# A change to a kernel

A Trainium2 kernel in raw Bass. Each change is traced through the code before it is run; then its result is given, and at the end why.

## The inputs

The reference program's inputs, by name, type and shape:

~~~text
x: float32 [3125, 256]
src: int32 [103125]
dst: int32 [103125]
edge_attr_2: float32 [103125, 2]
edge_type_16: int32 [103125]
L0_gnn_W_forward: float32 [64, 256]
L0_gnn_W_reverse: float32 [64, 256]
L0_gnn_attn_forward: float32 [1, 4, 64]
L1_gnn_W_self: float32 [256, 256]
L1_gnn_W_neigh: float32 [256, 256]
L2_gnn_Wf: float32 [16, 256, 256]
L2_gnn_Wb: float32 [16, 256, 256]
L2_gnn_loop_weight: float32 [256, 256]
L2_gnn_forward_bias: float32 [256]
L2_gnn_backward_bias: float32 [256]
L2_gnn_self_bias: float32 [256]
L3_gnn_W_P_w: float32 [256, 128]
L3_gnn_W_P_b: float32 [128]
L3_gnn_W_pos: float32 [1, 128]
L3_gnn_q1: float32 [128, 128]
L3_gnn_k1: float32 [128, 128]
L3_gnn_v1: float32 [128, 128]
L3_gnn_ln1_s: float32 [128]
L3_gnn_ln1_b: float32 [128]
L3_gnn_q2: float32 [128, 128]
L3_gnn_k2: float32 [128, 128]
L3_gnn_v2: float32 [128, 128]
L3_gnn_ln2_s: float32 [128]
L3_gnn_ln2_b: float32 [128]
L3_gnn_inv_w: float32 [128, 256]
L3_gnn_inv_b: float32 [256]
~~~

## The kernel

This version passes the check below. Parts that the changes do not touch are left out, as marked.

~~~python
import struct
from contextlib import ExitStack
import concourse.bass as bass
from concourse import mybir
def gnn_program(nc, x, src, dst, src_real, etype, attr, wf, wr, wft, wrt, attnt, w_self, w_neigh, rel_f, rel_b, loop_w,
                bias_f, bias_b, bias_self, wp, wp_b, w_pos, q1, k1, v1, ln1_s, ln1_b, q2, k2, v2, ln2_s, ln2_b,
                inv_w, inv_b, out, layers=4):
    f32, i32 = mybir.dt.float32, mybir.dt.int32
    ALU, ACT, AX = mybir.AluOpType, mybir.ActivationFunctionType, mybir.AxisListType
    P = 128
    N, C = 3125, 256
    NP = x.shape[0]
    NB = NP // P
# ... lines 14 to 16 left out
    G = 4
# ... lines 18 to 31 left out
    CHUNK = 4
# ... lines 33 to 43 left out
    with ctx:
        def sb(name, shape, dt=f32):
            return ctx.enter_context(nc.sbuf_tensor(name, shape, dt))
        def dram(name, shape):
            return nc.dram_tensor(name, shape, f32).ap()
        sems = {}
        def sem(name):
            if name not in sems:
                sems[name] = ctx.enter_context(nc.semaphore(name))
            return sems[name]
        def after(eng, name, value):
            if not (isinstance(value, int) and value <= 0):
                eng.wait_ge(sem(name), value)
        def groups(eng, body):
            for n in range(NG):
                body(n, n % R)
        PAIRS = RELS // 2
        def groups_beside(eng, body, unit):
            assert NG == PAIRS * (NB + 1)
            for i in range(NB + 1):
                for j in range(PAIRS):
                    body(i * PAIRS + j, j % R)
                    if i > 0:
                        unit(i - 1, j)
        x_sb = sb("x_sb", [P, NB * C])
        slots_d = sb("slots_d", [P, TP * KD])
        slots_s = sb("slots_s", [P, TP * KS])
        block_d = sb("block_d", [1, T], i32)
        block_s = sb("block_s", [1, T], i32)
        rows = sb("rows", [P, R * G, 264])
        onehot = sb("onehot", [P, R, G, P])
        msg = sb("msg", [P, R * G * 264])
        acc = sb("acc", [P, 6600])
        big1 = sb("big1", [P, NB * C])
        big2 = sb("big2", [P, NB * C])
        wring = sb("wring", [P, 2, 2, 512])
        xs = sb("xs", [P, 5, 256])
        xts = sb("xts", [P, 5, 256])
        bias = sb("bias", [P, 2, 256])
        iota_i = sb("iota_i", [P, P], i32)
        iota = sb("iota", [P, P])
        ident = sb("ident", [P, P])
        ones = sb("ones", [P, P])
        tri = sb("tri", [P, P])
        cnt = sb("cnt", [P, 32])
        base = sb("base", [P, 32])
        tiles_i = sb("tiles_i", [P, 32], i32)
        tiles_f = sb("tiles_f", [P, 32])
        incl = sb("incl", [P, 32])
        tend = sb("tend", [P, 4])
        tend_i = sb("tend_i", [P, 1], i32)
        small = sb("small", [P, 3 * 104])
        top8 = sb("top8", [P, 4, 8])
        cnt_c = sb("cnt_c", [P, 32])
        cnt_s = sb("cnt_s", [P, 32])
        tab_c = sb("tab_c", [P, 32])
        tab_s = sb("tab_s", [P, 32])
        unsorted = sb("unsorted", [1, 4], i32)
        in_order = sb("in_order", [1, 4])
        again = sb("again", [1, 4], i32)
        att = sb("att", [P, 3, G * H3])
        max0 = sb("max0", [P, R * G * HEADS])
        moments = sb("moments", [P, NB * 11])
        cols = sb("cols", [P, 8])
        ps = ctx.enter_context(nc.psum_tensor("ps", [P, 8, 512], f32))
        recs_d = dram("recs_d", [OFF + P * TP, KD])
        TRASH_C = T * P
        TRASH_S = TRASH_C + NCH * P * CHUNK
        codes = dram("codes", [(TRASH_S + NSG * P) // CHUNK, CHUNK])
        table0 = dram("table0", [NP, 2 * ROW0])
        table1 = dram("table1", [NP, C])
        table2f = dram("table2f", [RELS * NP, C])
        table2b = dram("table2b", [RELS * NP, C])
# ... lines 117 to 123 stand in the diff
        sd3_i = sd_i.rearrange("p (t w) -> p t w", w=KD)
        ss3_i = ss_i.rearrange("p (t w) -> p t w", w=KS)
        ss3 = slots_s[:, :].rearrange("p (t w) -> p t w", w=KS)
        key_i = acc[:, 0:EC].bitcast(i32)
        kb_i = acc[:, EC:2 * EC].bitcast(i32)
        other_i = acc[:, 3 * EC:4 * EC].bitcast(i32)
        etype_i = acc[:, 4 * EC:5 * EC].bitcast(i32)
        prod = acc[:, 5 * EC:6 * EC]
        ms0 = big2[:, 0:R * G * ROW0].rearrange("p (r g w) -> p r g w", r=R, g=G)
        lin0 = big2[:, R * G * ROW0:2 * R * G * ROW0].rearrange("p (r g w) -> p r g w", r=R, g=G)
        MS0 = 2 * R * G * ROW0
        scratch_gd = [acc[:, i * EC:(i + 1) * EC] for i in (2, 3, 4, 6)]
        attr_sb = rows[:, :, :].rearrange("p a b -> p (a b)")[:, 0:2 * EC]
        rec_d = big2[:, 0:EC * KD]
        row_d = big2[:, EC * KD:EC * (KD + 1)].bitcast(i32)
        OWN = EC * (KS + 1)
        tile_block = big1[:, OWN:OWN + T]
        tile_first = big1[0:1, OWN + T:OWN + 2 * T].bitcast(i32)
        iota_t_i = big1[0:32, OWN + 2 * T:OWN + 3 * T].bitcast(i32)
        tile_ge = big1[0:32, OWN + 2 * T:OWN + 3 * T]
        node_sc = big1[:, OWN + 3 * T:OWN + 3 * T + NB * 2 * HEADS].rearrange("p (b w a) -> p b w a", w=2, a=HEADS)
        iota_t = slots_s[0:32, 0:T]
        sc0 = att[:, :, :].rearrange("p a b -> p (a b)")[:, 0:R * G * HEADS].rearrange("p (r w) -> p r w", r=R)
        low = small[:, 236:240]
        ranges = small[:, 240:244]
        shift = small[:, 244:248]
        under = small[:, 248:252]
        eps0 = small[:, 252:256]
        raw0 = small[:, 272:272 + G * HEADS]
        first_src = small[:, 296:297].bitcast(i32)
        first_attr = small[:, 297:299]
        next_i = small[0:P - 1, 300:301].bitcast(i32)
        next_f = small[0:P - 1, 301:302]
        falls = small[:, 302:304]
        msgA = msg[:, :].rearrange("p (r g w) -> p r g w", r=R, g=G)
        res3 = msg[:, 0:R * G * W3].rearrange("p (r g w) -> p r g w", r=R, g=G)
        oneT = msg[:, R * G * W3:R * G * (W3 + P)].rearrange("p (r g w) -> p r g w", r=R, g=G)
        qk3 = big1[:, 0:R * G * D].rearrange("p (r g w) -> p r g w", r=R, g=G)
        rows4 = rows[:, :, :].rearrange("p (r g) w -> p r g w", g=G)
        emb = big2[:, 0:NB * D]
        q_sb = big2[:, NB * D:2 * NB * D]
        tab1 = acc[:, 0:5 * 512]
        tab = big2[:, NB * D:NB * D + 5 * 512]
        tab0 = msg[:, 0:NB * 2 * ROW0]
        xt_all = big1[:, :].rearrange("p (k n) -> p k n", k=2)
        rel_res = [big2[:, i * 512:(i + 1) * 512] for i in range(12)] + [msg[:, i * 512:(i + 1) * 512] for i in range(4)]
        pb_ring = msg[:, 4 * 512:8 * 512].rearrange("p (s w) -> p s w", s=4)
        src_i, dst_i, et_i, part_i = [big2[:, i * EC:(i + 1) * EC].bitcast(i32) for i in range(4)]
        left = big2[:, 4 * EC:4 * EC + SW]
        sort_end = 4 * EC + SW
        def chunk_column(i):
            return big2[:, i * NCH:(i + 1) * NCH]
        head_i, last_i = chunk_column(0).bitcast(i32), chunk_column(1).bitcast(i32)
        pure, mixed, bin_c, upto, look_c, pos_c, junk_c = [chunk_column(i) for i in range(2, 9)]
        single_i = big2[:, 9 * NCH:9 * NCH + NSG].bitcast(i32)
        bin_s, look_s, pos_s, junk_s = [big2[:, 9 * NCH + i * NSG:9 * NCH + (i + 1) * NSG] for i in range(1, 5)]
        eq_c = big1[:, 0:NB * NCH].rearrange("p (s c) -> p s c", s=NB)
        eq_s = big2[:, 9 * NCH + 5 * NSG:9 * NCH + (5 + NB) * NSG].rearrange("p (s c) -> p s c", s=NB)
        ge_s = big2[0:32, 9 * NCH + (5 + NB) * NSG:9 * NCH + (5 + NB) * NSG + T]
        KEPT = 5 * 512
        kept = msg[:, KEPT:KEPT + SORTED]
        singles = msg[:, KEPT + SORTED:KEPT + SORTED + NSG]
        to_c = msg[:, KEPT + SORTED + NSG:KEPT + SORTED + NSG + NCH].bitcast(i32)
        to_s = msg[:, KEPT + SORTED + NSG + NCH:KEPT + SORTED + 2 * NSG + NCH].bitcast(i32)
        codes_t = xs[:, :, :].rearrange("p a b -> p (a b)")[:, 0:-(-T // P) * P].rearrange("p (k n) -> p k n", n=P)
        decoded = [onehot[:, :, :, :].rearrange("p r g n -> p (r g n)")[:, i * T:(i + 1) * T].bitcast(i32) for i in range(2)]
        decoded.append(xts[:, 1:5, :].rearrange("p a b -> p (a b)")[:, 0:T].bitcast(i32))
        WP, WP_POS, LN1_S, LN1_B, LN2_S, LN2_B, EPS5, EPS6 = [cols[:, i:i + 1] for i in range(8)]
        w_loop, loop_bias = xs[:, 0:2, :], xs[0:1, 2, :]
        w_p = wring[:, 0, :, 0:D]
        w_qkv = {"e3a": wring[:, 1, 0, 0:3 * D], "e3b": wring[:, 1, 1, 0:3 * D]}
        w_inv = wring[:, 0, 0, D:D + C]
        inv_bias = wring[:, 0, 1, D:D + C]
        ln1_scale, ln1_bias = bias[:, 0, 0:D], bias[:, 0, D:2 * D]
        ln_cols = {"e3a": (LN1_S, LN1_B), "e3b": (LN2_S, LN2_B)}
        projtab = big2[:, 0:2 * 5 * 512].rearrange("p (s j w) -> p s j w", s=2, j=5)
        def bc(ap, shape):
            return ap.to_broadcast(shape)
# ... lines 202 to 208 stand in the diff
        def of(s, name):
            return name + "_again" if s == AGAIN else name
        def gathered(s, n, h):
            return 16 * G * (NG // R) * turn[s] + (16 * G // R) * (n - h) + 16 * G
        def gather_loop(pool, s, table, width, slots, words, word, free):
            for n in range(NG):
                h = n % R
                free(n, h)
                pool.nop(nofuse=True)
                for k in range(G):
                    j = h * G + k
                    at = (n * G + k) * words + word
                    nc.gpsimd.indirect_dma_start(
                        out=rows[:, j, 0:width], out_offset=None, in_=table[:, :],
                        in_offset=bass.IndirectOffsetOnAxis(ap=slots[:, at:at + 1], axis=0),
                    ).then_inc(sem(of(s, f"rows_ready{h}")), 16)
        def rows_summed(pool, s):
            return lambda n, h: after(pool, "group_sum", summed(s, n - R) if n >= R else 0)
        def rows_scored(pool, s):
            def free(n, h):
                if s == "e0":
                    after(pool, f"records_loaded{h}", (16 * G // R) * (n - h) + 16 * G)
                after(pool, of(s, "e0_ms"), n - R + 1)
            return free
        def rows_weighted(pool, s):
            return lambda n, h: after(pool, "att_res", NG * ATTENTIONS.index(s) + n - R + 1 if n >= R else 0)
        def one_hot(dve, s, slots, words, n, h):
            loc = slots[:, bass.ds(n * (G * words), G * words)].rearrange("p (t w) -> p t w", w=words)[:, :, 2:3]
            nc.vector.tensor_tensor(onehot[:, h, :, :], bc(here[s].unsqueeze(1), [P, G, P]),
                                    bc(loc, [P, G, P]), ALU.is_equal).then_inc(sem(of(s, "tile_onehot")), 1)
        def tile_blocks(block, n, engine):
            _, numbers = nc.values_load_multi_w_load_instructions(
                block[0:1, bass.ds(n * G, G)], engines=(engine,), min_val=0, max_val=NB - 1,
                skip_runtime_bounds_check_because="a count of blocks, cut off at NB - 1 when it was made")
            return numbers
        def summed(s, n):
            return sums0[s] + SUMS[s] * (n + 1)
        def sum_of(s, n, k, width):
            if s in ("e0", AGAIN):
# ... lines 248 to 256 stand in the diff
            def add(k):
                b = of_tile[k]
                if k % sums == 0:
                    after(dve, of(s, "group_sum"), sums0[s] + SUMS[s] * n + k // sums + 1)
                if before is None:
                    dve.drain()
                else:
                    before(k)
                added = nc.vector.tensor_tensor(acc[:, bass.ds(b * width, width)], acc[:, bass.ds(b * width, width)],
                                                sum_of(s, n, k, width), ALU.add)
                if k % adds == adds - 1:
                    added.then_inc(sem(of(s, "group_added")), 1)
                return added
            return add
        def add_group(dve, s, block, n, width):
            add = adder(dve, s, block, n, width)
            for k in range(G):
                add(k)
        def sum_group(pe, s, n, h, width, rhs):
# ... lines 276 to 282 stand in the diff
                last = nc.tensor.matmul(sum_of(s, n, k, width), onehot[:, h, k, :], rhs(k), start=True, stop=True)
                if k % sums == sums - 1:
                    last.then_inc(sem(of(s, "group_sum")), 1)
        def sum_pe(pe, s, width, loop=groups):
            def body(n, h):
                after(pe, "tile_onehot", onehots0[s] + n + 1)
                after(pe, f"rows_ready{h}", gathered(s, n, h))
                sum_group(pe, s, n, h, width, lambda k: rows[:, h * G + k, 0:width])
            loop(pe, body)
        AHEAD = 2
        def next_one_hot(dve, s, slots, words, n):
            if n < NG:
                after(dve, "group_sum", summed(s, n - R) if n >= R else 0)
                one_hot(dve, s, slots, words, n, n % R)
        def sum_dve(dve, s, slots, words, block, width, loop=groups):
            for n in range(AHEAD):
                next_one_hot(dve, s, slots, words, n)
            def body(n, h):
                next_one_hot(dve, s, slots, words, n + AHEAD)
                add_group(dve, s, block, n, width)
            loop(dve, body)
        DENSE = {"d0": (x_sb, 256, 2 * ROW0), "d1": (x_sb, 256, 512)}
        first = {s: NB * n for n, s in enumerate(DENSE)}
        def blocks(eng, body):
            body(0)
            with eng.Fori(1, NB // 5) as it:
                body(it)
        def dense_act(act, s):
            src_sb, width, _ = DENSE[s]
            def stage_block(it, j):
                nc.scalar.activation(xs[:, j, 0:width], src_sb[:, bass.ds((5 * it + j) * width, width)],
                                     ACT.Copy).then_inc(sem("block_xs"), 1)
            def body(it, more=True):
                for j in range(5):
                    after(act, "block_out", first[s] + 5 * it + j - 4)
                    after(act, "block_tr", first[s] + 5 * it + j + 1)
                    nc.scalar.activation(xts[:, j, 0:width], ps[:, j % 2, 0:width], ACT.Copy)\
                        .then_inc(sem("block_xt"), 1)
                    if more:
                        stage_block(it + 1, j)
                if s == "d0":
                    for j in range(5):
                        after(act, "block_out", first[s] + 5 * it + j + 1)
                        nc.scalar.activation(
                            node_sc[:, bass.ds(5 * it + j, 1), :, :].rearrange("p b w a -> p (b w) a"),
                            ps[:, 2 + j, 0:2 * ROW0].rearrange("p (w c) -> p w c", w=2)[:, :, F0:ROW0], ACT.Copy)\
                            .then_inc(sem("d0_sc"), 1)
                        nc.scalar.activation(tab0[:, bass.ds((5 * it + j) * (2 * ROW0), 2 * ROW0)], ps[:, 2 + j, 0:2 * ROW0],
                                             ACT.Copy).then_inc(sem("block_ev"), 1)
            after(act, "block_tr", first[s])
            for j in range(5):
                stage_block(0, j)
            body(0)
            with act.Fori(1, NB // 5 - 1) as it:
                body(it)
            body(NB // 5 - 1, more=False)
        def dense_pe(pe, s, weights):
            _, width, wide = DENSE[s]
            kin = width // P
            def product(it, j):
                after(pe, "block_xt", first[s] + 5 * it + j + 1)
                after(pe, "block_ev", first[s] + 5 * it + j - 4)
                for k in range(kin):
                    last = nc.tensor.matmul(ps[:, 2 + j, 0:wide], xts[:, j, k * P:(k + 1) * P],
                                            weights[:, k, 0:wide], start=(k == 0), stop=(k == kin - 1))
                last.then_inc(sem("block_out"), 1)
            def body(it):
                for j in range(5):
                    after(pe, "block_xs", first[s] + 5 * it + j + 1)
                    after(pe, "block_xt", first[s] + 5 * it + j - (1 if j else 0))
                    for k in range(kin):
                        last = nc.tensor.transpose(ps[:, j % 2, k * P:(k + 1) * P], xs[:, j, k * P:(k + 1) * P],
# ... lines 355 to 360 left out
        def table_store(sp, s, table, width, tab, whole):
            def body(it):
                after(sp, "block_ev", first[s] + 5 * it + 5)
                rows_of = tab[:, bass.ds(it * (5 * width), 5 * width)] if whole else tab[:, 0:5 * width]
                sp.dma_start(table[bass.ds(it * (5 * P), 5 * P), :].rearrange("(j p) w -> p j w", p=P),
                             rows_of.rearrange("p (j w) -> p j w", w=width)).then_inc(sem("table_stored"), 16)
            blocks(sp, body)
        TABLE_STORED = {s: 16 * (NB // 5) * (n + 1) for n, s in enumerate(["d0", "t2", "t3"])}
        TOP_STORED = [16 * len(range(h, NB // 5, 2)) for h in range(2)]
        W_LOADED = {"d0": 16 * 7, "d1": 16 * (7 + 4), "t2": 16 * (7 + 4 + 2 + 6 + 1 + 3 + 6)}
# ... lines 371 to 383 left out
        def count_bin(dve, b):
# ... lines 385 to 387 left out
            nc.vector.tensor_scalar(mask, kbf, iota[:, b:b + 1], 0.0, ALU.is_equal, ALU.add,
                                    accum_out=cnt[:, b:b + 1]).then_inc(sem("gd_count"), 1)
        def rank_bin(dve, b, steps):
            kbf, mask, scan, rank = scratch_gd
            nc.vector.tensor_scalar(mask, kbf, iota[:, bass.ds(b, 1)], 0.0, ALU.is_equal, ALU.add,
# ... lines 393 to 401 left out
        def whole_tiles(dve, tot, width, ti, tf, link):
            p = tot.shape[0]
            link(nc.vector.tensor_scalar(tf[0:p, 0:width], tot, float(P - 1), None, ALU.add))
            link(nc.vector.tensor_copy(ti[0:p, 0:width], tf[0:p, 0:width]))
            link(nc.vector.tensor_scalar(ti[0:p, 0:width], ti[0:p, 0:width], 7, None, ALU.logical_shift_right))
            link(nc.vector.tensor_copy(tf[0:p, 0:width], ti[0:p, 0:width]))
# ... lines 408 to 487 left out
        def count_codes(dve, bins, eq, counts, width, link):
            link(nc.vector.tensor_tensor(eq, bc(iota[:, 0:NB].unsqueeze(2), [P, NB, width]),
                                         bc(bins.unsqueeze(1), [P, NB, width]), ALU.is_equal))
# ... lines 491 to 509 left out
        def code_rows(dve, bins, eq, table, before, look, pos, junk, to, width, link):
            link(nc.vector.tensor_tensor(eq, eq, bc(table[:, 0:NB].unsqueeze(2), [P, NB, width]), ALU.mult))
# ... lines 512 to 545 left out
        def place_codes(pool):
            single_rows = codes.rearrange("r (w a) -> (r w) a", a=1)
            for i in range(NCH + NSG):
# ... lines 549 to 551 left out
                if i < NCH:
                    rows_out, at, what = codes, to_c[:, i:i + 1], kept[:, i * CHUNK:(i + 1) * CHUNK]
                else:
                    j = i - NCH
                    rows_out, at, what = single_rows, to_s[:, j:j + 1], singles[:, j:j + 1]
                nc.gpsimd.indirect_dma_start(
                    out=rows_out[:, :], out_offset=bass.IndirectOffsetOnAxis(ap=at, axis=0), in_=what, in_offset=None,
# ... lines 559 to 611 left out
        def e0_dve(dve, s):
# ... lines 613 to 619 left out
            def step(n, h):
# ... lines 621 to 645 left out
                heres = bc(iota[:, :].unsqueeze(1), [P, G, P])
# ... lines 647 to 653 left out
            def finish():
# ... lines 655 to 657 left out
                dve.wait_ge(sem(of(s, "group_added")), NG)
# ... lines 659 to 663 left out
        STRETCH = {"t2": 0, "t3": 1, "t4": 2}
        NORMED = {"t0": 0, "t1": 1, "t2": 2, "t3": 3, "t4": 4, "t5": 0}
        def tr(s, name):
            return ("t5_" if s == "t5" else "t_") + name
        def per_norm(s, value):
            return NB * NORMED[s] + value
        def per_block(s, value):
            return NB * STRETCH[s] + value
# ... lines 672 to 683 left out
        def link(ins):
            nc.vector.wait_ge(sem("vector"), done(ins))
# ... lines 686 to 744 left out
        def top_rows_pe(pe):
            def turn(m):
# ... lines 747 to 759 left out
            for m in range(NB + 1):
                if m < NB:
                    turn(m)
# ... lines 763 to 769 left out
        MOMENTS = {"t0": moments_in(moments), "t1": moments_in(moments), "t2": moments_in(moments), "t3": moments_in(moments), "t4": moments_in(moments), "t5": moments_in(big1)}
# ... lines 771 to 807 left out
        def kv_act(act, s, m):
            after(act, tr(s, "kv"), per_block(s, m + 1))
            nc.scalar.activation(kv_of(m), ps[:, KV_BANK[m % 2], 0:2 * D], ACT.Copy).then_inc(sem(tr(s, "tabled")), 1)
        def project_pe(pe, s, m, weights):
            after(pe, tr(s, "embt"), per_block(s, m + 1))
            after(pe, tr(s, "q_out"), per_block(s, m - 1))
            nc.tensor.matmul(ps[:, Q_BANK[m % 2], 0:D], embt_of(m), weights[:, 0:D], start=True, stop=True)\
                .then_inc(sem(tr(s, "q")), 1)
            after(pe, tr(s, "tabled"), per_block(s, m - 1))
# ... lines 817 to 820 left out
            pool.memset(acc[:, 0:NB * W3], 0.0).then_inc(sem("acc_zero"), 1)
# ... lines 822 to 875 left out
        def relate_pe(pe):
            def turn(m):
# ... lines 878 to 883 left out
            for s in range(STEPS2):
                if s in SLOT2:
                    turn(SLOT2[s])
# ... lines 887 to 913 left out
        def enter_dve(dve):
# ... lines 915 to 920 left out
            def take(m):
                after(dve, tr("t2", "q"), per_block("t2", m + 1))
                nc.vector.tensor_copy(both[:, :, m, :], ps[:, Q_BANK[m % 2], 0:2 * D].rearrange("p (h d) -> p h d", h=2))\
                    .then_inc(sem(tr("t2", "q_out")), 1)
            def biased(c):
                after(dve, tr("t2", "x_t"), per_block("t2", 5 * c + 5))
                part = x_sb[:, 5 * c * C:(5 * c + 5) * C].rearrange("p (b w) -> p b w", w=C)
                done(nc.vector.tensor_tensor(part, part, bc(inv_bias.unsqueeze(1), [P, 5, C]), ALU.add))
            for s in range(STEPS2):
# ... lines 930 to 932 left out
                if 0 <= s - 1 < NB:
                    after(dve, "t2_x", s)
                    stats[s - 1] = stats_block("t2", s - 1, x_of(s - 1))
                if 0 <= s - 2 < NB:
                    mean_block(dve, "t2", s - 2, stats[s - 2])
                if s - 3 in LASTS:
                    scale_chunk(dve, "t2", LASTS[s - 3])
# ... lines 940 to 943 left out
        def enter_act(act):
            def turned(m):
                after(act, tr("t2", "x_t"), per_block("t2", m + 1))
                after(act, "t2_p", m - 4)
                nc.scalar.activation(xts[:, m % 5, :], ps[:, XT_BANK[m % 2], 0:C], ACT.Copy).then_inc(sem("t2_xt"), 1)
            def embedded(m):
                after(act, "t2_p", m + 1)
                after(act, tr("t2", "kv"), per_block("t2", m - 4))
                nc.scalar.activation(embt_of(m), ps[:, ET_BANK[m % 2], 0:P], ACT.Identity, bias=WP)\
                    .then_inc(sem(tr("t2", "embt")), 1)
            for s in range(STEPS2):
                if s - 2 in LASTS:
                    root_chunk(act, "t2", LASTS[s - 2], EPS5)
                if s in SLOT2:
                    norm_block(act, "t2", SLOT2[s], x_of(SLOT2[s]), x_of(SLOT2[s]))
# ... lines 959 to 962 left out
                if s - 3 in SLOT2:
                    kv_act(act, "t2", SLOT2[s - 3])
        def enter_pe(pe):
            def turn(m):
                after(pe, tr("t2", "normed"), per_norm("t2", m + 1))
# ... lines 968 to 970 left out
                last.then_inc(sem(tr("t2", "x_t")), 1)
            def embed(m):
                after(pe, "t2_xt", m + 1)
                after(pe, tr("t2", "embt"), per_block("t2", m - 1))
# ... lines 975 to 977 left out
            def project(m):
                after(pe, tr("t2", "embt"), per_block("t2", m + 1))
                after(pe, tr("t2", "q_out"), per_block("t2", m - 1))
                nc.tensor.transpose(ps[:, Q_BANK[m % 2], 0:D], embt_of(m), ident[:, :])
                nc.tensor.matmul(ps[:, Q_BANK[m % 2], D:2 * D], embt_of(m), w_qkv["e3a"][:, 0:D], start=True, stop=True)\
                    .then_inc(sem(tr("t2", "q")), 1)
                after(pe, tr("t2", "tabled"), per_block("t2", m - 1))
                nc.tensor.matmul(ps[:, KV_BANK[m % 2], 0:2 * D], embt_of(m), w_qkv["e3a"][:, D:3 * D], start=True, stop=True)\
                    .then_inc(sem(tr("t2", "kv")), 1)
            for s in range(STEPS2):
                if s in SLOT2:
                    turn(SLOT2[s])
# ... lines 990 to 1007 left out
        def between_dve(dve):
            s = "t3"
            def take(m):
                after(dve, tr(s, "q"), per_block(s, m + 1))
                nc.vector.tensor_copy(q_of(m), ps[:, Q_BANK[m % 2], 0:D]).then_inc(sem(tr(s, "q_out")), 1)
            def scaled(c):
                part = emb3[:, 5 * c:5 * c + 5, :]
                after(dve, tr(s, "x_t"), per_block(s, 5 * c + 5))
# ... lines 1016 to 1034 left out
        def between_act(act):
            s = "t3"
            def embedded(m):
                after(act, tr(s, "x_t"), per_block(s, m + 1))
                after(act, tr(s, "kv"), per_block(s, m - 4))
# ... lines 1040 to 1050 left out
        def turn_emb(pe, s, m):
            after(pe, tr(s, "normed"), per_norm(s, m + 1))
            after(pe, tr(s, "embt"), per_block(s, m - 1))
            nc.tensor.transpose(ps[:, XT_BANK[m % 2], 0:P], emb_of(m), ident[:, :]).then_inc(sem(tr(s, "x_t")), 1)
        def between_pe(pe):
            for n in range(STEPS3):
                if n in SLOT3:
                    turn_emb(pe, "t3", SLOT3[n])
                if n - 1 in SLOT3:
                    project_pe(pe, "t3", SLOT3[n - 1], w_qkv["e3b"])
# ... lines 1061 to 1084 left out
        def leave_act(act):
            s = "t4"
            def embedded(m):
                after(act, tr(s, "x_t"), per_block(s, m + 1))
# ... lines 1089 to 1112 left out
        def leave_pe(pe):
            def result(m):
                after(pe, tr("t4", "embt"), per_block("t4", m + 1))
                after(pe, "t5_x", m - 3)
                nc.tensor.matmul(ps[:, Y_BANK[m % 4], 0:C], ident[:, :], x_of(m), start=True, stop=False)
                nc.tensor.matmul(ps[:, Y_BANK[m % 4], 0:C], embt_of(m), w_inv, start=False, stop=True)\
                    .then_inc(sem("t5_y"), 1)
            for n in range(STEPS3):
                if n in SLOT3:
                    turn_emb(pe, "t4", SLOT3[n])
                if n - 1 in SLOT3:
                    result(SLOT3[n - 1])
        ATTENTIONS = ["e3a", "e3b"]
        def att_groups(eng, step):
            for n in range(R):
                step(n, n, NG - n)
            for n0 in range(R, NG - R, R):
                for h in range(R):
                    step(n0 + h, h, NG)
            for n in range(NG - R, NG):
                step(n, n % R, NG - n)
        def att_act(act, s):
            start = NG * ATTENTIONS.index(s)
            def transposed(n, h):
                after(act, "att_tr", start + n + 1)
                nc.scalar.activation(oneT[:, h, :, :], ps[:, h % 2, :].rearrange("p (g e) -> p g e", g=G), ACT.Copy)\
                    .then_inc(sem("att_oneT"), 1)
            def exponents(n, h):
                after(act, "att_att", start + n + 1)
                after(act, "group_sum", summed(s, n - R) if not isinstance(n, int) or n >= R else 0)
                nc.scalar.activation(res3[:, h, :, D:W3], att[:, 1 + h % 2, :].rearrange("p (g a) -> p g a", a=H3),
                                     ACT.Exp).then_inc(sem("att_p"), 1)
            def step(n, h, left):
                exponents(n, h)
                if left > 2:
                    transposed(n + 2, (h + 2) % R)
            transposed(0, 0)
            transposed(1, 1)
            att_groups(act, step)
        def att_pe(pe, s):
            start = NG * ATTENTIONS.index(s)
            def transposes(n, h):
                after(pe, "tile_onehot", onehots0[s] + n + 1)
                after(pe, "att_oneT", start + n - 1)
                for k in range(G):
                    last = nc.tensor.transpose(ps[:, h % 2, k * P:(k + 1) * P], onehot[:, h, k, :], ident[:, :])
                last.then_inc(sem("att_tr"), 1)
            def queries(n, h):
                after(pe, "att_oneT", start + n + 1)
                after(pe, "att_qk", start + n - 1)
                of_tile = tile_blocks(block_s, n, mybir.EngineType.PE)
                for k in range(G):
                    b = of_tile[k]
                    last = nc.tensor.matmul(ps[:, 2 + h % 2, k * D:(k + 1) * D], oneT[:, h, k, :],
                                            q_sb[:, bass.ds(b * D, D)], start=True, stop=True)
                last.then_inc(sem("att_q"), 1)
            def sums(n, h):
                after(pe, "att_res", start + n + 1)
                sum_group(pe, s, n, h, W3, lambda k: res3[:, h, k, :])
            def step(n, h, left):
                if not isinstance(n, int) or n > 1:
                    sums(n - 2, (h - 2) % R)
                if left > 1:
                    queries(n + 1, (h + 1) % R)
                if left > 2:
                    transposes(n + 2, (h + 2) % R)
            transposes(0, 0)
            transposes(1, 1)
            queries(0, 0)
            att_groups(pe, step)
            sums(NG - 2, (NG - 2) % R)
            sums(NG - 1, (NG - 1) % R)
        def att_dve(dve, s):
# ... lines 1186 to 1192 stand in the diff
                    after(dve, "att_added", 2 * (start + n - 2) + (k + 1) // 2 - 4 * ATTENTIONS.index(s))
            def add_one(add, k):
                added = add(k)
                if added is not None and k in (0, 2):
                    added.then_inc(sem("att_added"), 1)
            def step(n, h, left):
                older = not isinstance(n, int) or n > 1
                add = adder(dve, s, block_s, n - 2, W3, lambda k: one_before(n, k)) if older else lambda k: None
                after(dve, "att_q", start + n + 1)
                after(dve, f"rows_ready{h}", gathered(s, n, h))
                nc.vector.tensor_tensor(qk3[:, h, :, :], ps[:, 2 + h % 2, :].rearrange("p (g d) -> p g d", d=D),
                                        rows4[:, h, :, 0:D], ALU.mult).then_inc(sem("att_qk"), 1)
                add_one(add, 0)
                dve.wait_ge(sem("att_qk"), start + n + 1)
                nc.vector.tensor_reduce(att[:, 0, :], qk3[:, h, :, :].rearrange("p g (a d) -> p (g a) d", d=HD),
                                        AX.X, ALU.add).then_inc(sem("att_red"), 1)
                add_one(add, 1)
                dve.wait_ge(sem("att_red"), start + n + 1)
                after(dve, "att_p", start + n - 1)
                nc.vector.tensor_scalar(att[:, 1 + h % 2, :], att[:, 0, :], 10.0, -10.0, ALU.min, ALU.max)\
                    .then_inc(sem("att_att"), 1)
                if left > 2:
                    after(dve, "group_sum", summed(s, n + 2 - R) if n + 2 >= R else 0)
                    one_hot(dve, s, slots_s, KS, n + 2, (h + 2) % R)
                add_one(add, 2)
                if not isinstance(n, int) or n > 0:
                    weighted(n - 1, (h - 1) % R)
                add_one(add, 3)
            def weighted(n, h):
                after(dve, "att_p", start + n + 1)
                nc.vector.tensor_tensor(
# ... lines 1224 to 1229 stand in the diff
            weighted(NG - 1, (NG - 1) % R)
            add_group(dve, s, block_s, NG - 2, W3)
            add_group(dve, s, block_s, NG - 1, W3)
        block_ = ctx.enter_context(nc.Block())
        @block_.sync
        def _(sp):
            def edges(a):
                return a.rearrange("(p f) -> p f", p=P)
            def weight(dst_ap, src_ap, name):
                sp.dma_start(dst_ap, src_ap).then_inc(sem(name), 16)
            weight(key_i, edges(dst), "gd_loaded")
            with nc.allow_non_contiguous_dma(reason="one word a partition, once"):
                weight(next_i, edges(dst)[1:P, 0:1], "gd_loaded")
            weight(other_i, edges(src_real), "gd_loaded")
            weight(etype_i, edges(etype), "gd_loaded")
            weight(attr_sb, attr.rearrange("(p f) w -> p (f w)", p=P), "gd_loaded")
            weight(first_src, src_real.rearrange("(a n) -> a n", a=1)[0:1, 0:1].partition_broadcast(P), "first_edge")
            weight(first_attr, attr[0:1, :].partition_broadcast(P), "first_edge")
            weight(x3, x.rearrange("(b p) c -> p b c", p=P), "x_loaded")
            for k in range(2):
                weight(wring[:, 0, k, 0:F0], wft[k * P:(k + 1) * P, :], "w_loaded")
                weight(wring[:, 0, k, ROW0:ROW0 + F0], wrt[k * P:(k + 1) * P, :], "w_loaded")
            weight(wring[0:F0, 1, 0, 0:C], wf, "w_loaded")
            weight(wring[0:F0, 1, 0, C:2 * C], wr, "w_loaded")
            weight(wring[0:F0, 1, 1, 0:HEADS], attnt, "w_loaded")
            sp.wait_ge(sem("fill"), 2)
            weight(codes.rearrange("r w -> (r w)")[0:T * P].rearrange("(p t) -> p t", p=P), slots_s[:, 0:T], "gs_filled")
            sp.wait_ge(sem("fill_edge"), 1)
            weight(recs_d[OFF:OFF + P * TP, :].rearrange("(p t) w -> p (t w)", p=P), slots_d[:, :], "gd_filled")
            weight(recs_d[EP:OFF, :].rearrange("(p t) w -> p (t w)", p=P), slots_d[:, 0:(OFF - EP) // P * KD], "gd_filled")
            sp.wait_ge(sem("gd_records"), 1)
            weight(recs_d[0:EP, :].rearrange("(p f) w -> p (f w)", p=P), rec_d, "gd_recorded")
            table_store(sp, "d0", table0, 2 * ROW0, tab0, True)
            for k in range(2):
                weight(wring[:, 0, k, 0:C], w_self[k * P:(k + 1) * P, :], "w_loaded")
                weight(wring[:, 0, k, C:2 * C], w_neigh[k * P:(k + 1) * P, :], "w_loaded")
            sp.wait_ge(sem("gd_filled"), 32)
            sp.wait_ge(sem("gd_recorded"), 16)
            sp.wait_ge(sem("gd_scattered"), 1)
            def records_load(n, h):
                after(sp, f"records_loaded{h}", (16 * G // R) * (n - h))
                _, starts = nc.values_load_multi_w_load_instructions(
                    tile_first[0:1, bass.ds(n * G, G)], engines=(mybir.EngineType.SP,), min_val=0, max_val=OFF + (T - 1) * P,
                    skip_runtime_bounds_check_because="128 * tile, less what blocks before fell short, or OFF more")
                for k in range(G):
                    sp.dma_start(slots_d[:, bass.ds((n * G + k) * KD, KD)], recs_d[bass.ds(starts[k], P), :])\
                        .then_inc(sem(f"records_loaded{h}"), 16)
            groups(sp, records_load)
            if layers > 1:
                sp.wait_ge(sem("e0_done"), 1)
                weight(src_i, edges(src), "gs_loaded")
                weight(dst_i, edges(dst), "gs_loaded")
                weight(et_i, edges(etype), "gs_loaded")
                for c in range(NB // 5):
                    after(sp, "block_ev", first["d1"] + 5 * c + 5)
                    sp.dma_start(table1[5 * c * P:(5 * c + 5) * P, :].rearrange("(j p) w -> p j w", p=P),
                                 tab1[:, c % 2 * 5 * C:(c % 2 + 1) * 5 * C].rearrange("p (j w) -> p j w", w=C))\
                        .then_inc(sem(f"top_stored{c % 2}"), 16)
            if layers > 2:
                weight(bias[:, 1, :], bias_f.rearrange("(a n) -> a n", a=1).partition_broadcast(P), "pf_bias")
                rk = rel_f.rearrange("r (k p) c -> r k p c", p=P)
                def w_load(q, s):
                    for k in range(2):
                        for r in range(2):
                            sp.dma_start(wring[:, s, k, r * C:(r + 1) * C],
                                         rk[bass.ds(q * 2 + r, 1), k, :, :].rearrange("a p c -> p (a c)"))\
                                .then_inc(sem(f"pf_w{s}"), 16)
                w_load(0, 0)
                w_load(1, 1)
                def pairs(q, s, more):
                    for g in range(NB // 5):
                        after(sp, "pf_ev", NB * q + 5 * g + 5)
# ... lines 1302 to 1339 left out
            if layers > 3:
# ... lines 1341 to 1347 left out
                for s, qkv in (("e3a", (q1, k1, v1)), ("e3b", (q2, k2, v2))):
# ... lines 1349 to 1356 left out
                def table_rows(s, table):
                    for c in range(NB // 5):
                        after(sp, tr(s, "tabled"), per_block(s, 5 * c + 5))
# ... lines 1360 to 1362 left out
                table_rows("t2", table3[0])
                table_rows("t3", table3[1])
# ... lines 1365 to 1373 left out
        def _(pool):
            pool.iota(iota_i[:, :], [[1, P]], base=0, channel_multiplier=0).then_inc(sem("iota"), 1)
            pool.iota(iota_t_i, [[1, T]], base=0, channel_multiplier=0).then_inc(sem("iota"), 1)
# ... lines 1377 to 1403 left out
            if layers > 1:
                pool.wait_ge(sem("e0_done"), 1)
                pool.iota(to_c, [[P, NCH]], base=TRASH_C // CHUNK, channel_multiplier=1).then_inc(sem("gs_trash"), 1)
                pool.iota(to_s, [[P, NSG]], base=TRASH_S, channel_multiplier=1).then_inc(sem("gs_trash"), 1)
                for h in range(2):
                    pool.wait_ge(sem(f"top_stored{h}"), TOP_STORED[h])
                gather_loop(pool, "e1", table1, C, sd_i, KD, 0, rows_summed(pool, "e1"))
# ... lines 1411 to 1414 left out
            if layers > 2:
                for s in range(2):
                    pool.wait_ge(sem(f"pf_stored{s}"), 32 * PAIRS * (NB // 5) // 2)
                gather_loop(pool, "e2f", table2f, C, sd_i, KD, 1, rows_summed(pool, "e2f"))
# ... lines 1419 to 1421 left out
                gather_loop(pool, "e2b", table2b, C, ss_i, KS, 1, rows_summed(pool, "e2b"))
            if layers > 3:
                clear_sums(pool, "t2_x")
                pool.wait_ge(sem("table_stored"), TABLE_STORED["t2"])
                gather_loop(pool, "e3a", table3[0], 2 * D, ss_i, KS, 0, rows_weighted(pool, "e3a"))
                clear_sums(pool, "att_emb")
                pool.wait_ge(sem("table_stored"), TABLE_STORED["t3"])
                gather_loop(pool, "e3b", table3[1], 2 * D, ss_i, KS, 0, rows_weighted(pool, "e3b"))
        @block_.scalar
        def _(act):
# ... lines 1432 to 1459 left out
            if layers > 3:
                act.wait_ge(sem("w_loaded"), W_LOADED["t2"])
                act.wait_ge(sem("cols_ready"), 1)
                enter_act(act)
                att_act(act, "e3a")
                between_act(act)
                att_act(act, "e3b")
                leave_act(act)
        @block_.vector
        def _(dve):
            dve.wait_ge(sem("iota"), 2)
            link(nc.vector.tensor_copy(iota[:, :], iota_i[:, :]))
# ... lines 1472 to 1564 left out
            if layers > 1:
# ... lines 1566 to 1568 left out
                link(nc.vector.tensor_copy(here_sum, iota[:, :]))
# ... lines 1570 to 1575 left out
                def group(n, h, begin=plain, end=plain):
                    next_one_hot(dve, "e1", slots_d, KD, n + AHEAD)
                    add = adder(dve, "e1", block_d, n, C)
# ... lines 1579 to 1583 left out
                for n in range(AHEAD):
                    next_one_hot(dve, "e1", slots_d, KD, n)
# ... lines 1586 to 1633 left out
                code_rows(dve, bin_s, eq_s, tab_s, iota[:, 0:NSG], look_s, pos_s, junk_s, to_s, NSG, link)
# ... lines 1635 to 1645 left out
                dve.wait_ge(sem("group_added"), adds0["e1"] + NG)
# ... lines 1647 to 1651 left out
            if layers > 2:
# ... lines 1653 to 1689 left out
                sum_dve(dve, "e2f", slots_d, KD, block_d, C, lambda eng, body: groups_beside(eng, body, pb_before))
                pb_out(NB - 1, PAIRS - 1)
                dve.wait_ge(sem("group_added"), adds0["e2f"] + ADDS["e2f"] * NG)
                mean_add(acc[:, 0:NB * C].rearrange("p (b w) -> p b w", w=C), deg)
                link(nc.vector.memset(acc[:, :], 0.0))
                link(nc.vector.tensor_copy(here_back, iota[:, :]))
                dve.sem_inc(sem("e2f_done"), 1)
                sum_dve(dve, "e2b", slots_s, KS, block_s, C + 1)
                dve.wait_ge(sem("w_loaded"), W_LOADED["t2"])
                link(nc.vector.tensor_tensor(WP, WP, WP_POS, ALU.add))
                dve.sem_inc(sem("cols_ready"), 1)
                dve.wait_ge(sem("group_added"), adds0["e2b"] + ADDS["e2b"] * NG)
            if layers > 3:
                dve.wait_ge(sem("self_out"), NB)
                enter_dve(dve)
                dve.wait_ge(sem("acc_zero"), 1)
                att_dve(dve, "e3a")
                dve.wait_ge(sem("group_added"), adds0["e3a"] + ADDS["e3a"] * NG)
                between_dve(dve)
                dve.wait_ge(sem("acc_zero"), 2)
                att_dve(dve, "e3b")
                dve.wait_ge(sem("group_added"), adds0["e3b"] + ADDS["e3b"] * NG)
                leave_dve(dve)
        @block_.tensor
        def _(pe):
# ... lines 1715 to 1734 left out
            if layers > 1:
# ... lines 1736 to 1759 left out
                sum_pe(pe, "e1", C, e1_groups)
            if layers > 2:
# ... lines 1762 to 1789 left out
                sum_pe(pe, "e2f", C, lambda eng, body: groups_beside(eng, body, pb))
                pe.wait_ge(sem("e2f_done"), 1)
                pe.wait_ge(sem("loop_twice"), 1)
                sum_pe(pe, "e2b", C + 1, lambda eng, body: groups_then(eng, body, self_pe))
            if layers > 3:
                pe.wait_ge(sem("w_loaded"), W_LOADED["t2"])
                enter_pe(pe)
                pe.wait_ge(sem(tr("t2", "q_out")), per_block("t2", NB))
                pe.wait_ge(sem(tr("t2", "tabled")), per_block("t2", NB))
                att_pe(pe, "e3a")
                between_pe(pe)
                pe.wait_ge(sem(tr("t3", "q_out")), per_block("t3", NB))
                pe.wait_ge(sem(tr("t3", "tabled")), per_block("t3", NB))
                att_pe(pe, "e3b")
# ... lines 1804 to 1826 left out
def host_arrays(x, src, dst, attr, etype, wf, wr, attn, w_self, w_neigh, rel_f, rel_b, loop_w, bias_f, bias_b, bias_self,
# ... lines 1828 to 1835 left out
    arrays = dict(x=tail(x, more_n, 0), src=tail(src, more_e, padded), dst=tail(dst, more_e, padded),
# ... lines 1837 to 1844 left out
~~~

## The check

Each version is built for the chip and then run in the instruction-level simulator with its race detector on. The run must end, and the outputs must be finite and agree with the reference within bounds. A version can fail by a data race, a semaphore race, a deadlock, NaN or inf, wrong values, a read of memory that it has not written, or a refusal by the build. The simulator fills memory that was never written with NaN and refuses most reads of bytes that still belong to an earlier tile. The race detector takes semaphore waits and drains, with what follows from them, as order. Queue order serves between TensorE's matmuls and transposes, except in the row-tile case below; on another engine it does not order a compute instruction's write after an earlier compute instruction's read, whatever the distance. It also counts as data races, when nothing orders them, two engines on one PSUM bank and 32-partition quadrant, reads included; two matmuls from different row tiles of one tiling mode into one bank and quadrant; and two Pool instructions in which different Q7 cores both read or both write the same 16 partitions, the cores being counted from each operand's start partition. A wait on an engine's compute instruction covers its earlier compute instructions. Most reads of SBUF or PSUM bytes last written under another tensor's name are refused, padding included.

## Change 1, to the kernel above

~~~diff
--- before.py
+++ after.py
@@ -117,7 +117,8 @@
         table3 = [dram("table3a", [NP, 2 * D]), dram("table3b", [NP, 2 * D])]
         here_sum = ps[:, 4, 0:P]
         here_back = ps[:, 6, 0:P]
-        here = {"e1": here_sum, "e2f": iota[:, :], "e2b": here_back, "e3a": iota[:, :], "e3b": iota[:, :]}
+        here_att = ps[:, 7, 0:P]
+        here = {"e1": here_sum, "e2f": iota[:, :], "e2b": here_back, "e3a": here_att, "e3b": here_att}
         x3 = x_sb[:, :].rearrange("p (b c) -> p b c", c=C)
         sd3 = slots_d[:, :].rearrange("p (t w) -> p t w", w=KD)
         sd_i, ss_i = slots_d[:, :].bitcast(i32), slots_s[:, :].bitcast(i32)
@@ -202,7 +203,7 @@
         STAGES, AGAIN = ["e0", "e1", "e2f", "e2b", "e3a", "e3b"], "e0x"
         turn = {s: n for n, s in enumerate(STAGES)} | {AGAIN: 0}
         groups0 = {s: NG * n for s, n in turn.items()}
-        SUMS, ADDS = dict.fromkeys(turn, 1) | dict.fromkeys(["e2b", "e3a", "e3b"], 2), dict.fromkeys(turn, 1) | {"e2b": 2}
+        SUMS, ADDS = dict.fromkeys(turn, 1) | dict.fromkeys(["e2b", "e3a", "e3b"], 2), dict.fromkeys(turn, 1) | dict.fromkeys(["e2b", "e3a", "e3b"], 2)
         sums0 = {s: sum(NG * SUMS[x] for x in STAGES[:n]) for s, n in turn.items()}
         adds0 = {s: sum(NG * ADDS[x] for x in STAGES[:n]) for s, n in turn.items()}
         onehots0 = {s: NG * (n - 1) for s, n in turn.items() if n > 0}
@@ -248,9 +249,10 @@
                 return ps[:, G * (n % 2) + k, 0:width]
             if s == "e2b":
                 return ps[:, (2 * n + k // 2) % 3 * 2 + k % 2, 0:width]
-            first_bank = 4 if s in ATTENTIONS else 0
             at = k % 2 * 256
-            return ps[:, first_bank + n % 2 * 2 + k // 2, at:at + width]
+            if s in ATTENTIONS:
+                return ps[:, 4 + (2 * n + k // 2) % 3, at:at + width]
+            return ps[:, n % 2 * 2 + k // 2, at:at + width]
         def adder(dve, s, block, n, width, before=None):
             of_tile = tile_blocks(block, n, mybir.EngineType.DVE)
             sums, adds = G // SUMS[s], G // ADDS[s]
@@ -276,7 +278,7 @@
             sums, adds = G // SUMS[s], G // ADDS[s]
             for k in range(G):
                 if k % adds == 0:
-                    if s == "e2b":
+                    if s == "e2b" or s in ATTENTIONS:
                         after(pe, "group_added", adds0[s] + max(2 * n + k // 2 - 2, 0))
                     else:
                         after(pe, of(s, "group_added"), adds0[s] + max(n - 1, 0))
@@ -1186,7 +1188,7 @@
             start = NG * ATTENTIONS.index(s)
             def one_before(n, k):
                 if k == 0:
-                    after(dve, "group_added", adds0[s] + n - 2)
+                    after(dve, "group_added", adds0[s] + ADDS[s] * (n - 2))
                 elif k == 2:
                     after(dve, "att_att", start + n + 1)
                 else:
@@ -1224,6 +1226,9 @@
                     res3[:, h, :, 0:D].rearrange("p g (a d) -> p g a d", d=HD),
                     rows4[:, h, :, D:2 * D].rearrange("p g (a d) -> p g a d", d=HD),
                     bc(res3[:, h, :, D:W3].unsqueeze(3), [P, G, H3, HD]), ALU.mult).then_inc(sem("att_res"), 1)
+            tables = {"e3a": "t2", "e3b": "t3"}[s]
+            dve.wait_ge(sem(tr(tables, "tabled")), per_block(tables, NB))
+            link(nc.vector.tensor_copy(here_att, iota[:, :]))
             one_hot(dve, s, slots_s, KS, 0, 0)
             one_hot(dve, s, slots_s, KS, 1, 1)
             att_groups(dve, step)
~~~

### Trace

1. The hunks in order.
   - `here_att = ps[:, 7, 0:P]` becomes `here` for e3a and e3b in place of `iota`.
   - `ADDS` becomes 2 for e3a and e3b, which moves `adds0["e3b"]` and the end values on `group_added`.
   - `sum_of` puts attention sums in bank `4 + (2n + k//2) % 3`, so banks 4 to 6 replace 4 to 7.
   - `sum_group` uses the half-group wait for attention.
   - `one_before` at k == 0 scales its count by `ADDS[s]`.
   - `att_dve` waits on "tabled", copies `iota` into bank 7 and links the copy.

2. Does the three-bank rotation reuse a bank too soon? Call u = 2n + k//2 the half number. Half 0 (n=0, k=0,1) is in bank 4, half 1 in bank 5, half 2 (n=1) in bank 6, and half 3 in bank 4 again. PE waits `adds0[s] + max(2 * n + k // 2 - 2, 0)`. For u=3 that is adds0+1.
   - With `adds = 2`, `if k % adds == adds - 1` increments `group_added` at k=1 and k=3, so adds0+1 means both tiles of half 0 have been read.
   - In general u-2 increments cover halves 0 to u-3, which are all earlier users of the bank. At n=10, k=2, u=21 (bank 4): the wait is for 19, so half 18 (bank 4) has been added.
   - The rotation is exactly guarded, and PE never writes a bank that DVE is still reading.

3. Do the two tiles in one bank disturb each other? Both matmuls have `start=True, stop=True`, at columns 0 and 256. The Trainium skill's PSUM page says `first_mm` clears bits and not data. Neither tile accumulates further, so the first keeps its values. DVE reads a half only after `group_sum` reaches `sums0[s] + 2n + k//2 + 1`, and `last.then_inc` for that half sits on k=1 or k=3. The bank is thus finished before its read.

4. Are the DVE adds still ordered against each other on `acc`? In step n the adder handles group n-2.
   - k=0 waits adds0 + 2(n-2). Groups 0 to n-3 give 2(n-2) increments, the last at k=3 of group n-3. At n=2 it waits adds0+0, where no earlier add exists in this stage.
   - k=1 waits `att_added` of 2(start+n-2)+1 less the 4 per earlier stage, which is add 0 of this group. The adds at k=0,2 carry `att_added` and those at k=1,3 carry `group_added`, so no instruction needs both.
   - k=2 waits `att_att` at start+n+1, whose instruction is issued after add 1 and covers it.
   - k=3 waits the second `att_added` of the group, i.e. add 2.
   - The tail's `add_group` passes no `before`, so each add is preceded by `dve.drain()`.
   The old unscaled n-2 would have been met early, but the diff scales it.

5. Can the finer wait lock PE and DVE together? PE's `sums(n-2)` in step n first waits `att_res` at start+n-1, which comes from `weighted(n-2)` in DVE step n-1. Its second half, u=2n-3, needs half 2n-6, the first half of group n-3; that is added at k=1 in DVE step n-1, before `weighted(n-2)`. Its first half needs half 2n-7, group n-4, from DVE step n-2. Neither asks more than `att_res` already does.
   - DVE's add 0 in step n waits for `sums(n-2)`, which needs only DVE work of step n-1.
   - At the end, `sums(NG-1)` second half is u=2NG-1 and needs half 2NG-4, the first half of group NG-2. `add_group(..., NG - 2, W3)` supplies it, needing only `sums(NG-2)`. Then the last add group follows.
   No cycle appears.

6. Do the stage totals meet? e3a makes 2·NG increments. DVE waits `adds0["e3a"] + ADDS["e3a"] * NG`, and `adds0["e3b"]` is that same value. The first halves of e3b wait adds0 + 0, already met. Stages up to e2b keep their constants, and e0's repeat still takes 1 under its own semaphore name. Earlier semaphore consumers do not shift.

7. Is bank 7 free when the copy writes it? The new lines wait `tr(tables, "tabled")` at `per_block(tables, NB)`: NB for t2 and 2·NB for t3. `kv_act` increments once per block after reading `KV_BANK`, so all the KV evacuations are done. That ACT wait also covers ACT's earlier copies from the XT and ET banks. PE's last table matmul is the kv one that `kv_act` waited on, so PE writes no bank after it until `att_pe`. That then uses banks 0,1 for transposes, 2,3 for queries and 4 to 6 for sums. ACT in attention reads only `h % 2`. Bank 7 belongs to DVE alone for the stage.

8. Could DVE's own `take` have read bank 7 shortly before the copy, an unordered write after read? `take` reads `Q_BANK[m % 2]`; the "tabled" chain covers takes only to about m = NB-3, through `q_out` at m-1. If `Q_BANK` held 7, the last takes could be open. The definition of `Q_BANK` is left out, so this cannot be charged. The printed wait on "tabled" suits bank 7 being a KV bank. This remains the residual risk.

9. Is the copy visible to the one-hots, and are they legal? `link` waits the "vector" semaphore for the copy before `one_hot(dve, s, slots_s, KS, 0, 0)`. `tensor_copy` writes fp32, a 4-byte dtype, as PSUM requires. `one_hot` then has one PSUM input (`here_att`) and one SBUF input (`loc`). The PSUM page limits a VectorE instruction to one PSUM tensor input, and this keeps to it. The values equal `iota`, so the comparison is unchanged.

10. Can later stages overwrite bank 7 under a reader? After e3a, PE enters `between_pe`, where `turn_emb` waits "normed" from ACT; before that PE has waited `tile_onehot` for group NG-1, after the last read of `here_att`. The e3b copy rewrites bank 7 after `group_added` waits cover those reads, and after "tabled" 2·NB covers PE and ACT. `leave_pe` likewise follows e3b's one-hots. In e3a, bank 6 also held `here_back`; its last e2b reads precede the `group_added` value that `sum_group` waits for.

11. Weighing: the counts agree on first, middle and last trips, and the semaphores have one incrementer each. The riskiest new access is DVE's write of `here_att` in bank 7, closed against PE and ACT by `dve.wait_ge(sem(tr(tables, "tabled")), per_block(tables, NB))` and for its readers by `link`. The only open possibility is a data race with the last `take`, which depends on the unseen `Q_BANK`. The forecast is that the version passes.

Verdict before the run: it passes the check (chance of passing: 86 in 100).

### Result

The version passed the check.

## Why change 1 passed

A near version failed with a data race:

~~~text
PsumBankConflict: PSUM bank conflict (core 0): DVE WRITE(ps) and the earlier Activation READ(ps) both use PSUM bank 7, partitions 0-31, and nothing orders them: the earlier instruction is Activation instruction #3065 and engine DVE is only synchronized with Activation instructions through #3064.
Prior Instruction I-39168 : ACT Activation wait:S[t_kv]>=24 out=[dt.float32@big1_set+5888:[[6400, 128], [1, 256]]] in=[dt.float32@ps_set+3584:[[4096, 128], [1, 256]], 0, 1, 0] func=ActivationFunctionType.Copy  update:S[t_tabled]++1
[cut]
~~~

From that version to this one:

~~~diff
--- before.py
+++ after.py
@@ -1227,4 +1227,6 @@
                     rows4[:, h, :, D:2 * D].rearrange("p g (a d) -> p g a d", d=HD),
                     bc(res3[:, h, :, D:W3].unsqueeze(3), [P, G, H3, HD]), ALU.mult).then_inc(sem("att_res"), 1)
+            tables = {"e3a": "t2", "e3b": "t3"}[s]
+            dve.wait_ge(sem(tr(tables, "tabled")), per_block(tables, NB))
             link(nc.vector.tensor_copy(here_att, iota[:, :]))
             one_hot(dve, s, slots_s, KS, 0, 0)
~~~

The weakest place is the new write `nc.vector.tensor_copy(here_att, iota[:, :])` into bank 7. The near version's message names the pair: a DVE WRITE and an Activation READ, both in bank 7, partitions 0-31. Instruction I-39168 reads `ps_set+3584`, and 3584 / 512 = 7. It waits `t_kv` >= 24, writes `big1_set+5888` (23 · 256) and raises `t_tabled`, so it is `kv_act` for block 23 of t2. `KV_BANK` at odd blocks is therefore 7.

The lines that differ are the `tables` lookup and `dve.wait_ge(sem(tr(tables, "tabled")), per_block(tables, NB))`. Without that wait DVE was synchronized with Activation only through #3064, and the reader is #3065. `NB` is 25, so t2's wait is for 25 and covers the 24th copy; t3's is for 50.

The deciding rule, from the check and the message, is that two engines on one bank and quadrant need an order. The PSUM page agrees and gives `PSUM_COLLISION` on the chip for overlapping accesses; that is not run here.

The freed bank needs three-bank rotation. PE's wait for `2 * n + k // 2 - 2` half-group adds covers the previous use of each bank, three halves back. The `link` orders the copy before the first `one_hot`.

The trace in hindsight. Step 7 decided it, with the wait on "tabled"; steps 2 and 5 close the rotation.

Step 5 is false in "which needs only DVE work of step n-1". The first half of `sums(n-2)` also needs half 2n-7, added in DVE step n-2, and `weighted(n-2)` waits for ACT's `att_p`. The absence of a cycle still holds.

Step 8 rested on the left-out `Q_BANK`, and step 7 took `KV_BANK` unseen. The message places bank 7 among the KV banks, and the pass settles that no unordered `take` conflicts with the copy under the checker. The counts in steps 2, 4 and 6 recompute correctly. The chip is not run.

To carry over. When a constant is moved into a PSUM bank freed from one stage, find the last access by another engine in the stage before, and check that the writing engine's own waits, with what follows from them, cover that access.
